# A change to a kernel

A Trainium2 kernel in Tile for eight cores. Each change is traced through the code before it is run; then its result is given, and at the end why.

## The inputs

From the reference program:

~~~python
kernel_name = 'mk_macaron_d2_jaxref_r4_8c5c6d'
~~~

The reference program's inputs, by name, type and shape, before any split over the cores:

~~~text
L0_attn_x: bfloat16 [8, 512, 256]
L0_attn_wq: bfloat16 [256, 256]
L0_attn_wk: bfloat16 [256, 256]
L0_attn_wv: bfloat16 [256, 256]
L0_attn_in_proj_w: bfloat16 [768, 256]
L0_attn_in_proj_b: bfloat16 [768]
L0_attn_out_w: bfloat16 [256, 256]
L0_attn_out_b: bfloat16 [256]
L0_ffn_Wg: bfloat16 [256, 8]
L0_ffn_W1: bfloat16 [8, 256, 1024]
L0_ffn_b1: bfloat16 [8, 1024]
L0_ffn_W2: bfloat16 [8, 1024, 256]
L0_ffn_b2: bfloat16 [8, 256]
L1_attn_w_q: bfloat16 [16, 256, 64]
L1_attn_w_k: bfloat16 [16, 256, 64]
L1_attn_w_v: bfloat16 [16, 256, 64]
L1_attn_w_o: bfloat16 [1024, 256]
L1_ffn_gate_w: bfloat16 [16, 256]
L1_ffn_w1: bfloat16 [16, 256, 128]
L1_ffn_w2: bfloat16 [16, 128, 256]
L1_ffn_w3: bfloat16 [16, 256, 128]
L1_ffn_ws1: bfloat16 [256, 256]
L1_ffn_ws2: bfloat16 [256, 256]
L1_ffn_ws3: bfloat16 [256, 256]
~~~

## The kernel

This version passes the check below. Parts that the changes do not touch are left out, as marked.

~~~python
import numpy as np
from concourse import mybir
import concourse.bass as bass
F32 = mybir.dt.float32
F16 = mybir.dt.float16
BF = mybir.dt.bfloat16
ALU = mybir.AluOpType
ACTF = mybir.ActivationFunctionType
AX = mybir.AxisListType
PE = mybir.EngineType.PE
def input_shard_spec():
    return {"L0_attn_x": (("core_a", "core_b", "hbm"), None, None)}
def _tables():
    i = np.arange(128, dtype=np.float32)
    theta = (np.float32(10000.0) ** (np.float32(-2.0) * (i - np.float32(1.0)) / np.float32(256))).astype(np.float32)
    ang = (theta[:, None] * np.arange(512, dtype=np.float32)[None, :]).astype(np.float32)
    cos = np.cos(ang.astype(np.float64)).astype(np.float32)
    sin = np.sin(ang.astype(np.float64)).astype(np.float32)
    r, c = np.arange(64), np.arange(128)
    big = np.float32(-60000.0)
    pA, mA = np.zeros((128, 2, 128), np.float32), np.zeros((128, 2, 128), np.float32)
    for t in range(2):
# ... lines 23 to 26 left out
    mB = np.where((r[:, None] == 63) | (r[None, :] > r[:, None]), big, 0.0).astype(np.float32)
    pB, mB = np.concatenate([pB, pB], 0), np.concatenate([mB, mB], 0)
    return cos, np.concatenate([sin, -sin], 1), np.eye(128, dtype=np.float32), pA.reshape(128, 256), pB, mA.reshape(128, 256), mB
class K:
    def __init__(self, tc, ins, outs):
        self.tc, self.nc, self.ins, self.out = tc, tc.nc, ins, outs[0]
    def load_first(self):
        nc, cp, ins = self.nc, self.cp, self.ins
        x_in = ins["L0_attn_x"]
        xbf = self.hq.tile([128, 4, 256], BF, name="xbf", tag="h4")
# ... lines 37 to 39 left out
        cos, sin, eye, pA, pB, mA, mB = _tables()
# ... lines 41 to 45 left out
        self.idh = cp.tile([128, 128], F16, name="idh")
        self.idb = cp.tile([128, 128], BF, name="idb")
        self.id8 = cp.tile([8, 8], F32, name="id8")
        self.blk = cp.tile([128, 128], BF, name="blk")
        self.sel8 = cp.tile([128, 8], F32, name="sel8")
        nc.gpsimd.dma_start(out=self.idh[:], in_=self.t["eye"][:])
        nc.gpsimd.dma_start(out=self.idb[:], in_=self.t["eye"][:])
        self.wg = cp.tile([128, 2, 8], BF, name="wg")
        nc.scalar.dma_start(out=self.wg[:], in_=ins["L0_ffn_Wg"].rearrange("(k p) e -> p k e", p=128))
        b1n = self.hq.tile([64, 128], BF, name="b1n", tag="h5")
# ... lines 56 to 59 left out
        self.mhalf = cp.tile([128, 4], F32, name="mhalf")
        nc.vector.memset(self.mhalf[:], -0.5)
        self.ones_b = cp.tile([128, 128], BF, name="ones_b")
        nc.vector.memset(self.ones_b[:], 1.0)
        self.ones_f = cp.tile([128, 128], F32, name="ones_f")
        nc.vector.memset(self.ones_f[:], 1.0)
        self.w1 = [self.hq.tile([128, 2, 2, 1024], BF, name="w1", tag="a%d" % j) for j in range(4)]
        self.w2 = self.bw.tile([128, 8, 8, 256], BF, name="w2", tag="w2")
        self.b2 = cp.tile([8, 256], BF, name="b2")
        for e in range(4):
            nc.sync.dma_start(out=self.w1[e // 2][:, e % 2], in_=ins["L0_ffn_W1"][e].rearrange("(k p) f -> p k f", p=128))
        self.x = cp.tile([128, 4, 256], F32, name="x")
        for i in range(4):
            nc.vector.tensor_copy(self.x[:, i, :], xbf[:, i, :])
        self.b1T = cp.tile([128, 64], F32, name="b1T")
        ps = self.pt.tile([128, 1024], BF, name="psb1", tag="T")
        nc.tensor.transpose(ps[:, 0:64], b1n[:], self.idb[0:64, 0:64])
        nc.vector.tensor_copy(self.b1T[:], ps[:, 0:64])
    def load_dma2(self, after):
        nc, cp, ins = self.nc, self.cp, self.ins
        for e in range(4, 8):
            d = nc.sync.dma_start(out=self.w1[e // 2][:, e % 2], in_=ins["L0_ffn_W1"][e].rearrange("(k p) f -> p k f", p=128))
            if e == 4:
                self.tc.add_manual_dep(d.ins, after.ins.name, mybir.DependencyInfo(mybir.DependencyClass.Sync, mybir.DependencyReason.DATA),
                                       reason="loads start behind the score exchange")
        nc.sync.dma_start(out=self.b2[:], in_=ins["L0_ffn_b2"][:, :])
        self.cos = cp.tile([128, 512], F32, name="cos")
        self.sin = cp.tile([128, 2, 512], F32, name="sin")
        self.pA = cp.tile([128, 2, 128], BF, name="pA")
        self.pB = cp.tile([128, 64], BF, name="pB")
        self.mA = cp.tile([128, 2, 128], BF, name="mA")
        self.mB = cp.tile([128, 64], BF, name="mB")
# ... lines 92 to 97 left out
        self.va = cp.tile([128, 4, 16, 32], F16, name="va")
        nc.gpsimd.memset(self.va[:], 0.0)
        self.hm = cp.tile([128, 2], F32, name="hm")
        nc.gpsimd.dma_start(out=self.hm[:], in_=self.t["hm"][:])
        self.wn = wn = {}
        for n in ("wq", "wk", "wv"):
            wn[n] = self.sp.tile([128, 2, 256], BF, name="n" + n)
            nc.sync.dma_start(out=wn[n][:], in_=ins["L0_attn_" + n].rearrange("(p two) i -> p two i", two=2))
        self.ipn = self.sp.tile([128, 6, 256], BF, name="ipn")
        nc.sync.dma_start(out=self.ipn[:], in_=ins["L0_attn_in_proj_w"].rearrange("(m p) i -> p m i", p=128))
        self.own = self.sp.tile([128, 2, 256], BF, name="own")
        nc.sync.dma_start(out=self.own[:], in_=ins["L0_attn_out_w"].rearrange("(m p) i -> p m i", p=128))
        self.bn = self.sp.tile([1, 2, 256], BF, name="bn")
        nc.sync.dma_start(out=self.bn.rearrange("p a d -> p (a d)")[:], in_=ins["L0_attn_in_proj_b"][0:512].unsqueeze(0))
        self.vb = cp.tile([1, 256], BF, name="vb")
        nc.sync.dma_start(out=self.vb[:], in_=ins["L0_attn_in_proj_b"][512:768].unsqueeze(0))
        self.ob = cp.tile([1, 256], BF, name="ob")
# ... lines 115 to 117 left out
        self.gwn = self.sp.tile([16, 256], BF, name="gwn")
# ... lines 119 to 127 left out
        self.selL = cp.tile([128, 16, 64], BF, name="selL")
        self.selB = cp.tile([128, 16, 128], BF, name="selB")
        nc.gpsimd.dma_start(out=self.selL[:], in_=tl.rearrange("p (s c) -> p s c", s=16))
        nc.gpsimd.dma_start(out=self.selB[:], in_=tb.rearrange("p (s c) -> p s c", s=16))
    def reload_w1(self):
        nc, ins = self.nc, self.ins
        self.w1 = [self.bw.tile([128, 2, 2, 1024], BF, name="w1", tag="h%d" % j) for j in range(4)]
        for e in range(8):
            nc.sync.dma_start(out=self.w1[e // 2][:, e % 2], in_=ins["L0_ffn_W1"][e].rearrange("(k p) f -> p k f", p=128))
    def load_ffn1(self):
        nc, ins = self.nc, self.ins
        F = [self.bw.tile([128, 4096], BF, name="fw", tag="h%d" % j) for j in range(4)]
# ... lines 140 to 151 left out
    def load_attn1(self):
        nc, ins = self.nc, self.ins
        A = self.bw.tile([128, 16384], BF, name="aww", tag="w2")
        self.aw = {}
        for i, n in enumerate(("q", "k", "v")):
            t = A[:, 2048 * i:2048 * (i + 1)].rearrange("p (k h c) -> p k h c", k=2, c=64)
            for dk in range(2):
                nc.sync.dma_start(out=t[:, dk], in_=ins["L1_attn_w_" + n][:, dk * 128:(dk + 1) * 128, :].rearrange("h p c -> p h c"))
            self.aw[n] = t
        self.awo = A[:, 6144:8192].rearrange("p (k d) -> p k d", d=256)
        nc.sync.dma_start(out=self.awo, in_=ins["L1_attn_w_o"].rearrange("(k p) d -> p k d", p=128))
    def prep_attn0(self):
        nc, cp = self.nc, self.cp
        self.wT = {}
        owp = self.sp.tile([128, 2, 16, 32], BF, name="owp")
        nc.vector.memset(owp[:], 0.0)
        nc.gpsimd.tensor_copy(owp[:, :, :, 0:16], self.own.rearrange("p m (h d) -> p m h d", d=16)[:])
        for n in ("wq", "wk", "wv"):
            ps = self.pt.tile([128, 2, 2, 128], BF, name="psw", tag="T")
            for dk in range(2):
                for eo in range(2):
                    nc.tensor.transpose(ps[:, dk, eo, :], self.wn[n][:, eo, dk * 128:(dk + 1) * 128], self.idb[:])
            t = cp.tile([128, 2, 2, 128], BF, name="T" + n)
            nc.vector.tensor_copy(t[:], ps[:])
            self.wT[n] = t
            yield
        for qi, n in enumerate(("q", "k")):
            t = cp.tile([128, 2, 16, 32], BF, name="ip" + n)
            nc.vector.memset(t[:], 0.0)
            ps = self.pt.tile([128, 2, 2, 128], BF, name="psw", tag="T")
            for eo in range(2):
                for m in range(2):
                    nc.tensor.transpose(ps[:, eo, m, :], self.ipn[:, 2 * qi + m, eo::2], self.idb[:])
            nc.vector.tensor_scalar(out=t[:, :, :, 0:16], in0=ps.rearrange("p e m (h d) -> p e (m h) d", d=16)[:],
                                    scalar1=0.25 if n == "q" else 1.0, scalar2=None, op0=ALU.mult)
            self.wT["ip" + n] = t
            yield
        t = cp.tile([128, 2, 256], BF, name="ipv")
        ps = self.pt.tile([128, 2, 2, 128], BF, name="psw", tag="T")
        for eo in range(2):
            for m in range(2):
                nc.tensor.transpose(ps[:, eo, m, :], self.ipn[:, 4 + m, eo::2], self.idb[:])
        nc.vector.tensor_copy(t[:], ps.rearrange("p e m o -> p e (m o)")[:])
        self.wT["ipv"] = t
        yield
        t = cp.tile([128, 4, 256], BF, name="owT")
        ps = self.pt.tile([128, 4, 2, 128], BF, name="psw2", tag="T")
        for g in range(4):
            for m in range(2):
                nc.tensor.transpose(ps[:, g, m, :], owp.rearrange("p m h d -> p m (h d)")[:, m, g * 128:(g + 1) * 128], self.idb[:])
        nc.vector.tensor_copy(t[:], ps.rearrange("p g m o -> p g (m o)")[:])
        self.wT["ow"] = t
        yield
        self.brow = cp.tile([1, 2, 16, 32], BF, name="brow")
        nc.vector.memset(self.brow[:], 0.0)
        for a in range(2):
            nc.vector.tensor_scalar(out=self.brow[:, a, :, 0:16], in0=self.bn.rearrange("p a (h d) -> p a h d", d=16)[:, a], scalar1=0.25 if a == 0 else 1.0,
                                    scalar2=None, op0=ALU.mult)
        nc.vector.memset(self.brow[:, 1, :, 16:17], 1.0)
        yield
        self.gwT = cp.tile([128, 2, 16], BF, name="gwT")
        ps = self.pt.tile([128, 2, 16], BF, name="psg", tag="T")
        for dk in range(2):
            nc.tensor.transpose(ps[:, dk, :], self.gwn[:, dk * 128:(dk + 1) * 128], self.idb[0:16, 0:16])
        nc.vector.tensor_copy(self.gwT[:], ps[:])
    def ln_hl(self, lo=True, keep=False, sp=None, xhT=None):
        nc, sp = self.nc, sp or self.sp
        xn = sp.tile([128, 4, 256], F32, name="xn", tag="xn") if lo or keep else None
        xh = sp.tile([128, 4, 256], F16, name="xh", tag="xh")
        if xhT is None:
            xhT = sp.tile([128, 2, 512], F16, name="xhT", tag="xhT")
        st = sp.tile([128, 4, 6], F32, name="st", tag="st")
        mv = sp.tile([128, 4, 2], F32, name="mv", tag="mv")
        ve = sp.tile([128, 4], F32, name="ve", tag="ve")
        rs = sp.tile([128, 4], F32, name="rs", tag="rs")
        nb = sp.tile([128, 4], F32, name="nb", tag="nb")
        if lo:
            xl = sp.tile([128, 4, 256], F16, name="xl", tag="xl")
            xlT = sp.tile([128, 2, 512], F16, name="xlT", tag="xlT")
# ... lines 231 to 236 left out
        for i in range(4):
# ... lines 238 to 240 left out
            ps = self.pt.tile([128, 2, 128], F16, name="psxh", tag="T")
# ... lines 242 to 247 left out
        if lo:
            for i in range(4):
                nc.vector.tensor_tensor(out=xl[:, i, :], in0=xn[:, i, :], in1=xh[:, i, :], op=ALU.subtract)
                ps = self.pt.tile([128, 2, 128], F16, name="psxl", tag="T")
# ... lines 252 to 256 left out
    def topk(self, xhT, xlT, res):
        nc, sp, tc = self.nc, self.sp, self.tc
        pk = self.pk
        zl = pk.tile([8, 512], F32, name="zl", tag="K")
# ... lines 261 to 265 left out
        ST = sp.tile([8, 512], F32, name="ST", tag="ST")
        nc.scalar.activation(ST[:], zl[:], ACTF.Tanh, scale=0.5)
        nc.vector.tensor_scalar(out=ST[:], in0=ST[:], scalar1=0.5, scalar2=0.5, op0=ALU.mult, op1=ALU.add)
        Sm = sp.tile([128, 32], F32, name="Sm", tag="Sm")
# ... lines 270 to 276 left out
        Sp = pk.tile([128, 4, 8], F32, name="Sp", tag="K")
        for i in range(4):
            nc.tensor.transpose(Sp[:, i, :], ST[:, i * 128:(i + 1) * 128], self.id8[:])
        S = sp.tile([128, 4, 8], F32, name="S", tag="S")
        nc.vector.tensor_copy(S[:], Sp[:])
        thr = sp.tile([128, 1], F32, name="thr", tag="thr")
# ... lines 283 to 285 left out
        NIT = 24
        for it in range(NIT):
            cmp = sp.tile([128, 256], BF, name="cmp", tag="cmp")
            cn = sp.tile([128, 1], BF, name="cn", tag="cn")
# ... lines 290 to 293 left out
            tot = pk.tile([128, 1], F32, name="tot", tag="K")
            nc.tensor.matmul(tot[:], lhsT=self.blk[:], rhs=cn[:], start=True, stop=True)
            u = sp.tile([128, 1], F32, name="u", tag="u")
            last = it == NIT - 1
# ... lines 298 to 301 left out
        t8 = sp.tile([128, 8], F32, name="t8", tag="t8")
        nc.vector.tensor_scalar(out=t8[:], in0=self.sel8[:], scalar1=thr[:, 0:1], scalar2=None, op0=ALU.mult)
        tb = pk.tile([128, 8], F32, name="tb", tag="K")
        nc.tensor.matmul(tb[:], lhsT=self.ones_f[:], rhs=t8[:], start=True, stop=True)
        tbs = sp.tile([128, 8], F32, name="tbs", tag="tbs")
        nc.vector.tensor_copy(tbs[:], tb[:])
        coef = sp.tile([128, 4, 8], F32, name="coef", tag="coef")
        nc.vector.tensor_tensor(out=coef[:], in0=S[:], in1=tbs.unsqueeze(1).to_broadcast([128, 4, 8]), op=ALU.is_ge)
        nc.vector.scalar_tensor_tensor(out=coef[:], in0=coef[:], scalar=0.5, in1=S[:], op0=ALU.mult, op1=ALU.mult)
        coefh = sp.tile([128, 4, 8], F16, name="coefh", tag="coefh")
        nc.vector.tensor_copy(coefh[:], coef[:])
        yield
        ctp = pk.tile([8, 4, 128], F16, name="ctp", tag="K")
        for i in range(4):
            nc.tensor.transpose(ctp[:, i, :], coefh[:, i, :], self.idh[:])
        cT = sp.tile([8, 4, 128], F16, name="cT", tag="cT")
# ... lines 318 to 320 left out
    def ffn0(self, first):
        nc, sp, tc = self.nc, self.sp, self.tc
        with tc.psum_pool(name="pt", bufs=2, reuse_waits="tile") as self.pt, tc.psum_pool(name="pk", bufs=1, reuse_waits="tile") as self.pk, \
                tc.psum_pool(name="ph", bufs=3, reuse_waits="tile") as ph, tc.psum_pool(name="po", bufs=2, reuse_waits="tile") as po:
            if first:
                self.load_first()
            else:
# ... lines 328 to 332 left out
            blk = 0
            prep = self.prep_attn0() if first else None
            psn = lambda shape, dt, name: ph.tile(shape, dt, name=name, tag="H")
            pipes = []
            def w2tile(i):
                psb = self.pk.tile([128, 256], F32, name="psb", tag="K")
                nc.tensor.matmul(psb[:], lhsT=res["cT"][:, i, :], rhs=self.b2[:], start=True, stop=True)
                for e in range(8):
                    ps = (po.tile([128, 256], F32, name="pso", tag="O") if e % 2 or first else ph.tile([128, 256], F32, name="pso", tag="H"))
                    for m in range(8):
                        nc.tensor.matmul(ps[:], lhsT=hs[e][:, m, i * 128:(i + 1) * 128], rhs=self.w2[:, e, m, :], start=m == 0, stop=m == 7)
                    if e == 0:
                        nc.vector.tensor_tensor(out=self.x[:, i, :], in0=psb[:], in1=self.x[:, i, :], op=ALU.add)
                    nc.vector.scalar_tensor_tensor(out=self.x[:, i, :], in0=ps[:], scalar=res["coef"][:, i, e:e + 1], in1=self.x[:, i, :],
                                                   op0=ALU.mult, op1=ALU.add)
                    if first and i == 0:
                        next(prep, None)
                    elif first and e > 1:
                        if e < 7 or i == 3:
                            next(pipes[-1], None)
                    elif len(pipes) > 1:
                        next(pipes[-2], None)
                if first:
                    g = self.pipe(i, psn if i < 3 else None)
                    next(g)
                    if i == 3:
                        next(pipes[-1], None)
                    pipes.append(g)
            E = mybir.EngineType
            with tc.manual_schedule(engines={PE, E.SP, E.DVE, E.Pool} if first else {PE}):
                for e in range(8):
                    h = (self.bw if first and e < 4 else self.hq).tile([128, 8, 512], BF, name="h%d" % e, tag=("h%d" if first or e > 3 else "a%d") % e)
                    for m in range(8):
                        ps = ph.tile([128, 512], F32, name="psh", tag="H")
# ... lines 367 to 369 left out
                        blk += 1
                        if blk in (2, 8) or (blk >= 13 and blk % 2):
                            next(tk, None)
                        if first and blk == 16:
                            self.load_dma2(self.cmp0)
                    hs.append(h)
                for _ in tk:
                    pass
                if not first:
                    self.load_ffn1()
                w2tile(0)
            with tc.manual_schedule(engines={PE}):
                if first:
                    for _ in prep:
                        pass
                    tc.keep_in_program_order(nc.scalar.preload_act_table_set("natural_log_exp_and_others"))
                    self.setup_attn0()
                for i in range(1, 4):
                    w2tile(i)
            if first:
                self.pipe3 = pipes[-1]
    def setup_attn0(self):
        ap, hq = self.ap, self.hq
        self.qh, self.ql, self.kk = (hq.tile([128, 2, 4, 512], F16, name=n, tag="a%d" % j) for j, n in enumerate(("qh", "ql", "kk")))
        om = hq.tile([128, 2, 2048], F16, name="om", tag="a3")
        self.oT = om[:, 0].rearrange("p (g t) -> p g t", g=4)
        self.Ms = om[:, 1].rearrange("p (g i c) -> p g i c", g=4, i=4)
        self.nc.gpsimd.memset(om[:, 1], 0.0)
    def pipe(self, i, psn):
        nc, sp, ap = self.nc, self.sp, self.ap
        t = slice(i * 128, (i + 1) * 128)
        T = lambda shape, dt, n: ap.tile(shape, dt, name=n, tag=n)
        st, mv, ve, rs, nb = (T([128, w], F32, "L" + n) for n, w in (("st", 6), ("mv", 2), ("ve", 1), ("rs", 1), ("nb", 1)))
        tt = sp.tile([128, 4, 2, 128], F32, name="tt", tag="xn")
        tv = sp.tile([128, 2, 2, 128], F32, name="tv", tag="xh")
        tx = sp.tile([128, 2, 2, 128], F32, name="tx", tag="xl")
# ... lines 406 to 414 left out
        yield
        psn = psn or self.psn3
        xT = T([128, 2, 2, 128], F16, "LxT")
        for a, src in enumerate((xh, xl)):
            ps = psn([128, 2, 128], F16, "psxT")
            for dk in range(2):
                nc.tensor.transpose(ps[:, dk, :], src[:, dk * 128:(dk + 1) * 128], self.idh[:])
# ... lines 422 to 424 left out
        for n in ("wq", "wk", "wv"):
            ps = psn([128, 2, 128], F32, "psr")
            terms = [(a, dk) for a in range(2 if n != "wv" else 1) for dk in range(2)]
            for eo in range(2):
                for c, (a, dk) in enumerate(terms):
                    nc.tensor.matmul(ps[:, eo, :], lhsT=self.wT[n][:, dk, eo, :], rhs=xT[:, a, dk, :], start=c == 0, stop=c == len(terms) - 1)
            t1, t2 = {"wq": (tt[:, 0], tt[:, 1]), "wk": (tt[:, 2], tt[:, 3]), "wv": (tv[:, 0], tv[:, 1])}[n]
            cosb = self.cos[:, t].unsqueeze(1).to_broadcast([128, 2, 128])
            if n == "wv":
                vf = tx[:, 1]
                nc.scalar.copy(vf, ps[:])
                nc.gpsimd.tensor_tensor(out=t1, in0=vf, in1=cosb, op=ALU.mult)
                for eo in range(2):
                    nc.gpsimd.tensor_tensor(out=t2[:, eo, :], in0=vf[:, 1 - eo, :], in1=self.sin[:, eo, t], op=ALU.mult)
                yv = T([128, 2, 128], F16, "yv")
                nc.gpsimd.tensor_tensor(out=yv[:], in0=t1, in1=t2, op=ALU.add)
                y[n] = (yv,)
            else:
                yf, yh, yl = T([128, 2, 128], F32, "yf" + n), T([128, 2, 128], BF, "yh" + n), T([128, 2, 128], BF, "yl" + n)
                nc.vector.tensor_tensor(out=t1, in0=ps[:], in1=cosb, op=ALU.mult)
                for eo in range(2):
                    nc.vector.tensor_tensor(out=t2[:, eo, :], in0=ps[:, 1 - eo, :], in1=self.sin[:, eo, t], op=ALU.mult)
                (nc.vector if i == 3 else nc.gpsimd).tensor_tensor(out=yf[:], in0=t1, in1=t2, op=ALU.add)
                nc.scalar.copy(yh[:], yf[:])
# ... lines 449 to 451 left out
        for a, (n, src) in enumerate((("q", "wq"), ("k", "wk"))):
            w = self.wT["ip" + n].rearrange("p e h d -> p e (h d)")
            ps = psn([128, 4, 128], F32, "psq")
            br = self.brow.rearrange("p a h d -> p a (h d)")
            for g in range(4):
                c = 0
                for s in y[src]:
                    for eo in range(2):
                        nc.tensor.matmul(ps[:, g, :], lhsT=w[:, eo, g * 128:(g + 1) * 128], rhs=s[:, eo, :], start=c == 0, stop=False)
                        c += 1
                nc.tensor.matmul(ps[:, g, :], lhsT=br[:, a, g * 128:(g + 1) * 128], rhs=self.ones_b[0:1, :], start=False, stop=True)
            if n == "k":
                nc.scalar.copy(self.kk[:, 0, :, t], ps[:])
                nc.vector.tensor_tensor(out=self.kk[:, 1, :, t], in0=ps[:], in1=self.kk[:, 0, :, t], op=ALU.subtract)
            else:
                th, tl = T([128, 4, 128], F16, "th"), T([128, 4, 128], F16, "tl")
                nc.scalar.copy(th[:], ps[:])
                for x in range(2):
                    if i == 3 and x == 1:
                        nc.vector.tensor_scalar(out=self.qh[:, x, :, t], in0=th[:], scalar1=self.hm[:, x:x + 1], scalar2=None, op0=ALU.mult)
                    else:
                        nc.scalar.activation(self.qh[:, x, :, t], ps[:], ACTF.Identity, scale=self.hm[:, x:x + 1])
                nc.vector.tensor_tensor(out=tl[:], in0=ps[:], in1=th[:], op=ALU.subtract)
                for x in range(2):
                    (nc.vector if i == 3 else nc.gpsimd).tensor_scalar(out=self.ql[:, x, :, t], in0=tl[:], scalar1=self.hm[:, x:x + 1], scalar2=None, op0=ALU.mult)
            if n == "q":
                yield
        ps = psn([128, 256], F32, "psv")
        for eo in range(2):
            nc.tensor.matmul(ps[:], lhsT=y["wv"][0][:, eo, :], rhs=self.wT["ipv"][:, eo, :], start=eo == 0, stop=False)
        nc.tensor.matmul(ps[:], lhsT=self.ones_b[0:1, :], rhs=self.vb[:], start=False, stop=True)
        nc.scalar.copy(self.va[:, i, :, 0:16], ps.rearrange("p (h d) -> p h d", d=16)[:])
        yield
    def attn0(self):
        nc, sp, ap, tc = self.nc, self.sp, self.ap, self.tc
        self.reload_w1()
        va, oT, Ms = self.va, self.oT, self.Ms
        qh, ql = [self.qh[:, x] for x in range(2)], [self.ql[:, x] for x in range(2)]
        kh, kl = self.kk[:, 0], self.kk[:, 1]
        with tc.psum_pool(name="pa", bufs=3, reuse_waits="tile") as pa, tc.psum_pool(name="pb2", bufs=1, reuse_waits="tile") as pb:
            nps = [0]
            def psn3(shape, dt, name):
                nps[0] += 1
                return pb.tile(shape, dt, name=name, tag=("po", "pl")[nps[0] % 2])
            self.psn3 = psn3
            def mtile(g, i, x):
                N = (i + 1) * 128
                ps = pa.tile([128, 2, 512], F32, name="psm", tag="A")
                for a in range(2):
                    r = slice(64 * a, 64 * a + 64)
                    nc.tensor.matmul(ps[:, a, 0:N], lhsT=qh[x][r, g, i * 128:(i + 1) * 128], rhs=kh[r, g, 0:N], start=True, stop=True)
                for t in range(2):
                    for a in range(2):
                        r = slice(64 * a, 64 * a + 64)
                        c0 = i * 128 + 64 * t
                        nc.tensor.matmul(ps[:, a, c0:c0 + 64], lhsT=self.mA[r, t, :], rhs=self.mB[r, :], start=False, stop=True, skip_group_check=True)
                c0 = 32 * x + 16
                nc.vector.tensor_reduce(out=Ms[:, g, i, c0:c0 + 65:64], in_=ps[:, :, 0:N], axis=AX.X, op=ALU.max, negate=True)
                if i == 3 and x == 1:
                    pend_end.append([g, 2])
            def maxend(g):
                mt = pa.tile([128, 2, 1024], F16, name="mt", tag="A")
                for i in range(4):
                    nc.tensor.transpose(mt[:, 0, i * 128:(i + 1) * 128], Ms[:, g, i, :], self.idh[:])
                for x in range(2):
                    nc.vector.scalar_tensor_tensor(out=ql[x][:, g, :], in0=mt[:, 0, 0:512], scalar=self.hm[:, x:x + 1], in1=ql[x][:, g, :], op0=ALU.mult, op1=ALU.add)
            acc = {}
            def pv(g, kt, Ps):
                q0 = kt * 128
                if kt == 0:
                    acc[g] = (pb.tile([128, 512], F32, name="po", tag="po"), pb.tile([128, 512], F32, name="pl", tag="pl"))
                po, pl = acc[g]
                for t, lh in ((po, None), (pl, self.ones_b[:, 0:32])):
                    for j in range(4):
                        r = slice(32 * j, 32 * j + 32)
                        nc.tensor.matmul(t[r, q0:512], lhsT=va[:, kt, g * 4 + j, :] if lh is None else lh, rhs=Ps[j % 2][:, j // 2, q0:512],
                                         start=kt == 0, stop=kt == 3, tile_position=(0, 32 * j), skip_group_check=True)
                if kt == 3:
                    R = ap.tile([128, 512], F32, name="R", tag="R")
# ... lines 531 to 533 left out
            def ptile(g, kt, jj):
                q0 = kt * 128
                ps = pa.tile([128, 2, 512], F32, name="pss", tag="A")
                for n, (kt_, qt_) in enumerate(((kh, qh[jj]), (kl, qh[jj]), (kh, ql[jj]))):
                    for a in range(2):
                        r = slice(64 * a, 64 * a + 64)
                        nc.tensor.matmul(ps[:, a, q0:512], lhsT=kt_[r, g, q0:q0 + 128], rhs=qt_[r, g, q0:512],
                                         start=n == 0, stop=n == 2)
                for t in range(2):
                    for a in range(2):
                        r = slice(64 * a, 64 * a + 64)
                        c0 = q0 + 64 * t
                        nc.tensor.matmul(ps[:, a, c0:c0 + 64], lhsT=self.pA[r, t, :], rhs=self.pB[r, :], start=False, stop=True, skip_group_check=True)
                P = self.hq.tile([128, 2, 512], BF, name="P", tag="h%d" % (4 + nP[0] % 4))
                nP[0] += 1
                nc.scalar.activation(P[:, :, q0:512], ps[:, :, q0:512], ACTF.Exp)
                return P
            pend_end = []
            early = [(g, i, jj) for i in range(3) for g in range(2) for jj in range(2)]
            mlist = [(g, 3, jj) for g in range(2) for jj in range(2)] + [(g, i, jj) for g in range(2, 4) for i in range(4) for jj in range(2)]
            nP = [0]
            plist = [(g, kt, jj) for g in range(4) for kt in range(4) for jj in range(2)]
            def nextm():
                if mlist:
                    mtile(*mlist.pop(0))
                for e in pend_end:
                    e[1] -= 1
                if pend_end and (pend_end[0][1] <= 0):
                    maxend(pend_end.pop(0)[0])
            with tc.manual_schedule(engines={PE}):
                for k, m in enumerate(early):
                    mtile(*m)
                    if k >= 2:
                        next(self.pipe3, None)
                for _ in self.pipe3:
                    pass
                for n in range(4):
                    nextm()
                prev, cur = None, []
                for n, (g, kt, jj) in enumerate(plist):
                    cur.append(ptile(g, kt, jj))
                    nextm()
                    if jj == 1:
                        if prev is not None:
                            pv(*prev)
                        prev, cur = (g, kt, cur), []
                pv(*prev)
        with tc.psum_pool(name="pz", bufs=2, reuse_waits="tile") as pz:
            for i in range(4):
                ps = pz.tile([128, 256], F32, name="psx", tag="Z")
                for g in range(4):
                    nc.tensor.matmul(ps[:], lhsT=oT[:, g, i * 128:(i + 1) * 128], rhs=self.wT["ow"][:, g, :], start=g == 0, stop=False)
                nc.tensor.matmul(ps[:], lhsT=self.ones_b[0:1, :], rhs=self.ob[:], start=False, stop=True)
                nc.vector.tensor_tensor(out=self.x[:, i, :], in0=ps[:], in1=self.x[:, i, :], op=ALU.add)
    def ffn1(self, last=False, xT=None):
        nc, sp, fp, tc = self.nc, self.sp, self.fp, self.tc
        with tc.psum_pool(name="pt", bufs=1 if last else 2, reuse_waits="tile") as self.pt, tc.psum_pool(name="pf", bufs=2, reuse_waits="tile") as pf, \
                tc.psum_pool(name="py", bufs=1, reuse_waits="tile") as py:
            self.ffn1_body(pf, py, last, xT)
    def ffn1_last(self, pf, py, xT, cbc, order, gate_exp):
        nc, fp, tc = self.nc, self.fp, self.tc
        for pi, (i0, i1) in enumerate(((0, 3), (3, 4))):
            T = (i1 - i0) * 128
            t = slice(128 * i0, 128 * i1)
            yp = py.tile([128, 2 - pi, 512], F32, name="yp", tag="Y%d" % pi)
            pend = []
            def second(n, a2, w2):
                for i in range(i1 - i0):
                    nc.tensor.matmul(yp[:, i // 2, (i % 2) * 256:(i % 2) * 256 + 256], lhsT=a2[:, i * 128:(i + 1) * 128], rhs=w2,
                                     start=n == 0 and i % 2 == 0, stop=n == len(order) - 1, skip_group_check=True)
            for n, (kind, e) in enumerate(order):
                p1 = pf.tile([128, T], F32, name="p1", tag="P1")
                p3 = pf.tile([128, T], F32, name="p3", tag="P3")
# ... lines 607 to 610 left out
                sg = fp.tile([128, T], BF, name="sgh", tag="sg")
                with tc.issue_after(gate_exp.ins):
                    nc.scalar.activation(sg[:], p1[:], ACTF.Silu)
                a = fp.tile([128, T], BF, name="ah", tag="a")
                nc.vector.tensor_tensor(out=a[:], in0=p3[:], in1=sg[:], op=ALU.mult)
                if kind == "e":
                    a2 = fp.tile([128, T], BF, name="a2h", tag="a2")
# ... lines 618 to 621 left out
                if len(pend) > 8:
                    second(*pend.pop(0))
            for p in pend:
                second(*p)
            xo = self.op.tile([128, 2 * T], BF, name="xo%d" % pi)
            nc.vector.scalar_tensor_tensor(out=xo[:], in0=yp.rearrange("p a b -> p (a b)")[:, 0:2 * T], scalar=0.5,
                                           in1=self.x.rearrange("p i d -> p (i d)")[:, 256 * i0:256 * i1], op0=ALU.mult, op1=ALU.add)
            every = self.op.tile([128, 8, 2 * T], BF, name="every%d" % pi)
# ... lines 630 to 633 left out
            for r in range(8):
                (nc.scalar if r % 2 and pi else nc.sync).dma_start(out=self.out[r, t].rearrange("(i p) d -> p i d", p=128),
                                                                   in_=every[:, r, :].rearrange("p (i d) -> p i d", d=256))
    def ffn1_body(self, pf, py, last, xT):
# ... lines 638 to 641 left out
        zl = self.pt.tile([128, 4, 16], F32, name="zl1", tag="T")
# ... lines 643 to 645 left out
        T = lambda n, sh=[128, 4, 16], dt=F32: sp.tile(sh, dt, name=n, tag=n)
# ... lines 647 to 674 left out
        ctp = self.pt.tile([16, 4, 128], BF, name="ctp1", tag="T")
# ... lines 676 to 679 left out
        cd = self.dp.tile([16, 512], BF, name="cd", tag="cd")
        nc.sync.dma_start(out=cd[:], in_=cT[:])
        cbc = self.cbp.tile([128, 16, 512], BF, name="cbc", tag="cbc")
# ... lines 683 to 685 left out
        def second(n, a2, w2):
            for i in range(4):
                nc.tensor.matmul(ypa[:, i // 2, (i % 2) * 256:(i % 2) * 256 + 256], lhsT=a2[:, i * 128:(i + 1) * 128], rhs=w2,
                                 start=n == 0 and i % 2 == 0, stop=n == len(order) - 1, skip_group_check=True)
# ... lines 690 to 692 left out
        ypa = py.tile([128, 2, 512], F32, name="ypa", tag="Y")
        pend = []
        for n, (kind, e) in enumerate(order):
            p1 = pf.tile([128, 512], F32, name="p1", tag="P1")
            p3 = pf.tile([128, 512], F32, name="p3", tag="P3")
# ... lines 698 to 703 left out
            sg = fp.tile([128, 512], BF, name="sg", tag="sg")
            with tc.issue_after(gate_exp.ins):
                nc.scalar.activation(sg[:], p1[:], ACTF.Silu)
            a = fp.tile([128, 512], BF, name="a", tag="a")
            nc.vector.tensor_tensor(out=a[:], in0=p3[:], in1=sg[:], op=ALU.mult)
            if kind == "e":
                a2 = fp.tile([128, 512], BF, name="a2", tag="a2")
# ... lines 711 to 720 left out
    def attn1(self):
        nc, sp, ap, tc = self.nc, self.sp, self.ap, self.tc
        aw = {n: self.aw[n].rearrange("p k h c -> p k (h c)") for n in ("q", "k", "v")}
        xs = ap.tile([128, 4, 256], F32, name="xs")
        qk = {n: ap.tile([128, 8, 512], BF, name="a1" + n) for n in ("q", "k")}
        v = ap.tile([128, 4, 1024], BF, name="a1v")
        zT = ap.tile([128, 8, 512], BF, name="zT")
        cnt = ap.tile([128, 2, 2], F32, name="cnt")
        flag = ap.tile([1, 1], mybir.dt.int32, name="flag")
# ... lines 730 to 733 left out
        with tc.psum_pool(name="pa", bufs=2, reuse_waits="tile") as pa, tc.psum_pool(name="pl", bufs=1, reuse_waits="tile") as pb, \
                tc.psum_pool(name="pz", bufs=3, reuse_waits="tile") as pz:
            pls = pb.tile([128, 2, 128], F32, name="pls")
            pos, Ps, acc = {}, {}, {}
            def proj(n, m):
                ps = pz.tile([128, 512], F32, name="psq1", tag="po")
                for dk in range(2):
                    nc.tensor.matmul(ps[:], lhsT=aw[n][:, dk, m * 128:(m + 1) * 128], rhs=xT[:, dk, :], start=dk == 0, stop=dk == 1)
                (nc.scalar.copy if m == 0 and n == "k" else nc.vector.tensor_copy)(qk[n][:, m, :], ps[:])
            def vproj(c, i):
                ps = pz.tile([128, 512], F32, name="psv1", tag="po")
                for dk in range(2):
                    nc.tensor.matmul(ps[:], lhsT=xT[:, dk, i * 128:(i + 1) * 128], rhs=aw["v"][:, dk, c * 512:(c + 1) * 512], start=dk == 0, stop=dk == 1)
                nc.vector.tensor_copy(v[:, i, c * 512:(c + 1) * 512], ps[:])
            def score(n):
                hp, kt = n // 4, n % 4
                ps = pa.tile([128, 2, 512], F32, name="pss1", tag="A")
# ... lines 751 to 753 left out
                P = self.Pp.tile([128, 2, 512], BF, name="P", tag="P")
                nc.scalar.activation(P[:], ps[:], ACTF.Exp, scale=0.125)
                Ps[n] = P
                if kt == 1:
                    acc[hp] = self.Ap.tile([128, 2, 512], BF, name="acc", tag="acc")
# ... lines 759 to 761 left out
            def pv(n):
                hp, kt = n // 4, n % 4
                if kt == 0:
                    pos[hp] = pz.tile([128, 512], F32, name="po1", tag="po")
                P = Ps.pop(n)
                for j in range(2):
                    r = slice(64 * j, 64 * j + 64)
                    h = hp * 2 + j
                    nc.tensor.matmul(pos[hp][r, :], lhsT=v[:, kt, h * 64:(h + 1) * 64], rhs=P[:, j, :], start=kt == 0, stop=kt == 3,
                                     tile_position=(0, 64 * j), skip_group_check=True)
                if kt == 3:
                    nc.vector.tensor_copy(zT[:, hp, :], pos[hp][:])
            def lsum(hp):
                for c in range(4):
                    for j in range(2):
                        nc.tensor.matmul(pls[64 * j:64 * j + 64, hp // 4, :], lhsT=self.selL[:, 4 * c + hp % 4, :], rhs=acc[hp][:, j, c * 128:(c + 1) * 128],
                                         start=hp == 0 and c == 0, stop=hp % 4 == 3 and c == 3, tile_position=(0, 64 * j), skip_group_check=True)
            def norm(hf):
                Rb = ap.tile([128, 128], BF, name="Rb%d" % hf)
                g = ap.tile([128, 128], BF, name="g%d" % hf)
# ... lines 782 to 785 left out
                for s4 in range(4):
                    hp = hf * 4 + s4
                    ps = pz.tile([128, 512], F32, name="prb", tag="po")
# ... lines 789 to 813 left out
            pc = pz.tile([1, 4], F32, name="pc", tag="po")
            nc.tensor.matmul(pc[:], lhsT=self.ones_f[:, 0:1], rhs=cnt.rearrange("p a b -> p (a b)")[:], start=True, stop=True)
            cs = ap.tile([1, 1], F32, name="cs")
# ... lines 817 to 832 left out
    def outproj(self, pz, zT, xs):
        nc = self.nc
        for i in range(4):
            ps = pz.tile([128, 256], F32, name="psz", tag="Z")
            for m in range(8):
                nc.tensor.matmul(ps[:], lhsT=zT[:, m, i * 128:(i + 1) * 128], rhs=self.awo[:, m, :], start=m == 0, stop=m == 7)
            nc.vector.tensor_tensor(out=self.x[:, i, :], in0=ps[:], in1=xs[:, i, :], op=ALU.add)
    def attn1_max(self, qk, v, zT):
        nc, tc = self.nc, self.tc
        q, k, z = (t.rearrange("p m t -> p (m t)") for t in (qk["q"], qk["k"], zT))
        with tc.psum_pool(name="fs", bufs=2) as fs, tc.psum_pool(name="ft", bufs=2) as ft, tc.psum_pool(name="fo", bufs=2) as fo, tc.sbuf_pool(name="fb", bufs=2) as fb:
            with tc.For_i(0, 8, 1) as hp:
                for j in range(2):
                    r = slice(64 * j, 64 * j + 64)
                    qb = fb.tile([64, 512], BF, name="fq", tag="q")
                    kb = fb.tile([64, 512], BF, name="fk", tag="k")
                    vb = fb.tile([128, 4, 64], BF, name="fv", tag="v")
                    zb = fb.tile([64, 512], BF, name="fz", tag="z")
# ... lines 851 to 853 left out
                    for i in range(4):
                        ps = fs.tile([128, 512], F32, name="fps", tag="S")
                        nc.tensor.matmul(ps[:], lhsT=qb[:, i * 128:(i + 1) * 128], rhs=kb[:], start=True, stop=True)
                        m = fb.tile([128, 1], F32, name="fm", tag="m")
                        nc.vector.tensor_reduce(out=m[:], in_=ps[:], axis=AX.X, op=ALU.max)
                        nc.vector.tensor_scalar(out=m[:], in0=m[:], scalar1=-0.125, scalar2=None, op0=ALU.mult)
                        P = fb.tile([128, 512], BF, name="fP", tag="P")
                        l = fb.tile([128, 1], F32, name="fl", tag="l")
# ... lines 862 to 864 left out
                        pt = ft.tile([128, 4, 128], BF, name="fpt", tag="T")
                        for kt in range(4):
                            nc.tensor.transpose(pt[:, kt, :], P[:, kt * 128:(kt + 1) * 128], self.idb[:])
                        PT = fb.tile([128, 4, 128], BF, name="fPT", tag="PT")
                        nc.vector.tensor_copy(PT[:], pt[:])
                        po = fo.tile([64, 128], F32, name="fpo", tag="O")
# ... lines 871 to 874 left out
    def run(self):
        tc, nc = self.tc, self.nc
        with tc.sbuf_pool(name="cp", bufs=1) as self.cp, tc.sbuf_pool(name="sp", bufs=1) as self.sp, \
                tc.tile_pool(name="dp", bufs=1, space=bass.MemoryType.DRAM) as self.dp:
            self.ev = self.cp.tile([128, 8, 32], F32, name="ev")
            with tc.sbuf_pool(name="bw", bufs=1, reuse_waits="tile") as self.bw:
                self.layers()
    def layers(self):
            tc, nc = self.tc, self.nc
            if True:
                with tc.sbuf_pool(name="hq", bufs=1, reuse_waits="tile") as self.hq:
                    with tc.sbuf_pool(name="ap0", bufs=1, reuse_waits="tile") as self.ap:
                        self.ffn0(True)
                        self.attn0()
                    self.ffn0(False)
            with tc.sbuf_pool(name="cb", bufs=1, reuse_waits="tile") as self.cbp, tc.sbuf_pool(name="fp", bufs=6, reuse_waits="tile") as self.fp:
                self.ffn1()
                self.load_attn1()
            with tc.sbuf_pool(name="ap1", bufs=1, reuse_waits="tile") as self.ap, tc.sbuf_pool(name="Pp1", bufs=6, reuse_waits="tile") as self.Pp, \
                    tc.sbuf_pool(name="Ap1", bufs=2, reuse_waits="tile") as self.Ap:
                xT = self.attn1()
            with tc.sbuf_pool(name="cb2", bufs=1, reuse_waits="tile") as self.cbp, tc.sbuf_pool(name="fp2", bufs=10, reuse_waits="tile") as self.fp, \
                    tc.sbuf_pool(name="og", bufs=1, reuse_waits="tile") as self.op:
                self.ffn1(True, xT)
def kernel(tc, ins, outs):
    K(tc, ins, outs).run()
~~~

## The check

Each version is built for the chip and then run in the instruction-level simulator with its race detector on. The run must end, and the outputs must be finite and agree with the reference within bounds. A version can fail by a data race, a semaphore race, a deadlock, NaN or inf, wrong values, a read of memory that it has not written, or a refusal by the build. The simulator fills memory that was never written with NaN and refuses most reads of bytes that still belong to an earlier tile. Tile gives a tile its slot at its first write; tiles of one tag take their slots in the order in which the code first writes them, while other ready work may be reordered; a deadlock over slots is found when the kernel is built.

## Change 1, to the kernel above

~~~diff
--- before.py
+++ after.py
@@ -334,6 +334,7 @@
             prep = self.prep_attn0() if first else None
             psn = lambda shape, dt, name: ph.tile(shape, dt, name=name, tag="H")
             pipes = []
+            ml = [[(g, i, x) for g in range(4) for x in range(2)] for i in range(2)]
             def w2tile(i):
                 psb = self.pk.tile([128, 256], F32, name="psb", tag="K")
                 nc.tensor.matmul(psb[:], lhsT=res["cT"][:, i, :], rhs=self.b2[:], start=True, stop=True)
@@ -352,6 +353,12 @@
                             next(pipes[-1], None)
                     elif len(pipes) > 1:
                         next(pipes[-2], None)
+                    if first and (i == 2 and e > 3 or i == 3 and e > 2):
+                        for _ in range(2):
+                            q = ml[0] if i == 2 or e == 2 else ml[1]
+                            if q:
+                                m = q.pop(0)
+                                self.mtile(*m, psn([128, 2, 256], F32, "psm"))
                 if first:
                     g = self.pipe(i, psn if i < 3 else None)
                     next(g)
@@ -454,12 +461,13 @@
             ps = psn([128, 4, 128], F32, "psq")
             br = self.brow.rearrange("p a h d -> p a (h d)")
             for g in range(4):
+                nc.tensor.matmul(ps[:, g, :], lhsT=br[:, a, g * 128:(g + 1) * 128], rhs=self.ones_b[0:1, :], start=g == 0, stop=False, skip_group_check=True)
+            for g in range(4):
                 c = 0
                 for s in y[src]:
                     for eo in range(2):
-                        nc.tensor.matmul(ps[:, g, :], lhsT=w[:, eo, g * 128:(g + 1) * 128], rhs=s[:, eo, :], start=c == 0, stop=False)
                         c += 1
-                nc.tensor.matmul(ps[:, g, :], lhsT=br[:, a, g * 128:(g + 1) * 128], rhs=self.ones_b[0:1, :], start=False, stop=True)
+                        nc.tensor.matmul(ps[:, g, :], lhsT=w[:, eo, g * 128:(g + 1) * 128], rhs=s[:, eo, :], start=False, stop=c == 4, skip_group_check=True)
             if n == "k":
                 nc.scalar.copy(self.kk[:, 0, :, t], ps[:])
                 nc.vector.tensor_tensor(out=self.kk[:, 1, :, t], in0=ps[:], in1=self.kk[:, 0, :, t], op=ALU.subtract)
@@ -482,6 +490,19 @@
         nc.tensor.matmul(ps[:], lhsT=self.ones_b[0:1, :], rhs=self.vb[:], start=False, stop=True)
         nc.scalar.copy(self.va[:, i, :, 0:16], ps.rearrange("p (h d) -> p h d", d=16)[:])
         yield
+    def mtile(self, g, i, x, ps):
+        nc = self.nc
+        N = (i + 1) * 128
+        for a in range(2):
+            r = slice(64 * a, 64 * a + 64)
+            nc.tensor.matmul(ps[:, a, 0:N], lhsT=self.qh[r, x, g, i * 128:(i + 1) * 128], rhs=self.kk[r, 0, g, 0:N], start=bool(a == 0 or ps.shape[2] == 512), stop=True, skip_group_check=True)
+        for t in range(2):
+            for a in range(2):
+                r = slice(64 * a, 64 * a + 64)
+                c0 = i * 128 + 64 * t
+                nc.tensor.matmul(ps[:, a, c0:c0 + 64], lhsT=self.mA[r, t, :], rhs=self.mB[r, :], start=False, stop=True, skip_group_check=True)
+        c0 = 32 * x + 16
+        nc.vector.tensor_reduce(out=self.Ms[:, g, i, c0:c0 + 65:64], in_=ps[:, :, 0:N], axis=AX.X, op=ALU.max, negate=True)
     def attn0(self):
         nc, sp, ap, tc = self.nc, self.sp, self.ap, self.tc
         self.reload_w1()
@@ -495,18 +516,7 @@
                 return pb.tile(shape, dt, name=name, tag=("po", "pl")[nps[0] % 2])
             self.psn3 = psn3
             def mtile(g, i, x):
-                N = (i + 1) * 128
-                ps = pa.tile([128, 2, 512], F32, name="psm", tag="A")
-                for a in range(2):
-                    r = slice(64 * a, 64 * a + 64)
-                    nc.tensor.matmul(ps[:, a, 0:N], lhsT=qh[x][r, g, i * 128:(i + 1) * 128], rhs=kh[r, g, 0:N], start=True, stop=True)
-                for t in range(2):
-                    for a in range(2):
-                        r = slice(64 * a, 64 * a + 64)
-                        c0 = i * 128 + 64 * t
-                        nc.tensor.matmul(ps[:, a, c0:c0 + 64], lhsT=self.mA[r, t, :], rhs=self.mB[r, :], start=False, stop=True, skip_group_check=True)
-                c0 = 32 * x + 16
-                nc.vector.tensor_reduce(out=Ms[:, g, i, c0:c0 + 65:64], in_=ps[:, :, 0:N], axis=AX.X, op=ALU.max, negate=True)
+                self.mtile(g, i, x, pa.tile([128, 2, 512], F32, name="psm", tag="A"))
                 if i == 3 and x == 1:
                     pend_end.append([g, 2])
             def maxend(g):
@@ -549,8 +559,8 @@
                 nc.scalar.activation(P[:, :, q0:512], ps[:, :, q0:512], ACTF.Exp)
                 return P
             pend_end = []
-            early = [(g, i, jj) for i in range(3) for g in range(2) for jj in range(2)]
-            mlist = [(g, 3, jj) for g in range(2) for jj in range(2)] + [(g, i, jj) for g in range(2, 4) for i in range(4) for jj in range(2)]
+            early = [(g, 2, jj) for g in range(4) for jj in range(2)]
+            mlist = [(g, 3, jj) for g in range(4) for jj in range(2)]
             nP = [0]
             plist = [(g, kt, jj) for g in range(4) for kt in range(4) for jj in range(2)]
             def nextm():
@@ -567,8 +577,9 @@
                         next(self.pipe3, None)
                 for _ in self.pipe3:
                     pass
-                for n in range(4):
+                for n in range(2):
                     nextm()
+                maxend(pend_end.pop(0)[0])
                 prev, cur = None, []
                 for n, (g, kt, jj) in enumerate(plist):
                     cur.append(ptile(g, kt, jj))
~~~

### Trace

1. The hunks in diff order.
 - `ml` in `ffn0`: two lists of eight (g, i, x), for i=0 and i=1.
 - `w2tile`: when `first`, at i=2 with e>3 or i=3 with e>2, up to two calls of `self.mtile` on `psn([128, 2, 256], F32, "psm")`, which comes from pool `ph`, tag "H".
 - `pipe`: the four bias matmuls (`br`) of `psq` go first, with start only at g=0. The weight matmuls then accumulate.
 - New method `mtile`: score matmuls, mask matmuls and a VectorE max into `Ms`, for either tile shape.
 - `attn0`: the local `mtile` calls the method with a [128, 2, 512] tile from `pa`.
 - `early` becomes i=2 for all g, `mlist` becomes i=3 for all g. Two `nextm` calls, then one explicit `maxend`.

2. `ml` and its consumption. At i=2, e=4..7 gives 4 trips × 2 = 8 pops, which is all of `ml[0]`. At i=3, e=3..7 gives 10 attempts; `q = ml[0] if i == 2 or e == 2 else ml[1]` selects `ml[1]`, whose eight entries go at e=3..6, and e=7 finds an empty list. Together with 8 early and 8 in `mlist`, that is 32 of 4·4·2 = 32 (g, i, x). No entry is lost or repeated.

3. Are `qh`, `kk` and `Ms` there before the first new read? `setup_attn0` runs before `w2tile(1)`, so the names exist. An i=0 entry reads `kk[r, 0, g, 0:128]` and `qh` columns 0..127, which pipe 0 writes. Pipe 0 is created at the end of `w2tile(0)`, advanced once there by `next(g)`, then at e=2..6 of `w2tile(1)`, five times, and twice more by `next(pipes[-2])` at e=0 and e=1 of `w2tile(2)`. For i=1, pipe 1 is created after `w2tile(1)` and gets five advances at e=2..6 of `w2tile(2)` and two more at e=0 and e=1 of `w2tile(3)`. The yields in the left-out lines of `pipe` cannot be counted. The printed ones are one before the transposes, one after the q stage and one at the end. Even pipe 0 is read only from e=4 of `w2tile(2)`, after all of these advances, so no fault shows here. `Ms` is zeroed by `gpsimd.memset(om[:, 1], 0.0)`, and Tile orders the later VectorE write behind it.

4. The `psq` hunk. The tile [128, 4, 128] F32 is 4·128·4 = 2048 B, one bank. The g=0 bias matmul has start and clears the bits of the bank over all four quadrants (M=128). For g=1..3, start=False meets clear bits in disjoint columns and overwrites. Weight matmuls then add over set bits. This is the Trainium skill's idiom for groups sharing a bank ("PSUM — Partial Sum Buffer"): first_mm only on the first matmul there. `c += 1` now precedes the matmul, so `stop=c == 4` is on the fourth term if `y[src]` holds two entries; the assignment for wq and wk is left out, and stop has no effect on hardware. Could the bias and the weights come from distinct row tiles? The bias has K=1 at partition 0 and the weights K=128 cover all rows, so they share row group 0 and cannot be two separate row tiles side by side. Values close.

5. The accumulate flags in `mtile` with the small tile. [128, 2, 256] F32 is 2·256·4 = 2048 B: both halves a=0 (bytes 0..1023) and a=1 (1024..2047) are in one bank. `start=bool(a == 0 or ps.shape[2] == 512)` gives start for a=0 only. Then a=1 finds clear bits and overwrites. Masks at c0 = i·128 + 64t reach column 256 at most for i=1, t=1, inside the half. They add over set bits. The reduce reads `ps[:, :, 0:N]` with N=128 or 256, all written. So the numbers would be right if the writes were serial.

6. Are those writes serial? For a=0, `r = slice(0, 64)`: lhsT and rhs start at partition 0, K=64. For a=1, `r = slice(64, 128)`: they start at partition 64. The row position follows the operands' start partition, so these are two row tiles, rows 0..63 and 64..127, each writing all 128 output partitions.

 First trip, (0, 0, 0): matmul a=0 writes columns 0..127 of half 0, and the next TensorE instruction a=1 writes columns 0..127 of half 1, same bank, same four quadrants. The mask loop then alternates a=0, a=1, a=0, a=1 with 64 columns each, again in the same bank.

 Does anything wait between them? Both are on TensorE, and no other engine's instruction or semaphore stands between. The Trainium skill's TensorE page says matmuls on different row groups run concurrently, with starts about 4 ns apart. Its PSUM page says that different row tiles may not access one bank at the same time, and that two such writes into one bank × quadrant raise the collision from 4 fp32 columns up; here it is 64 to 256. Completion in program order does not help, since the streams overlap in time.

 Does Tile serialize them? Its bank tracker keeps two engines apart, but two TensorE instructions get queue order only, which suffices except across row tiles. That is exactly this case.

7. The old form, for contrast. `pa.tile([128, 2, 512], F32)` is 4096 B, so a=0 and a=1 sat in two banks, as they still do for the calls inside `attn0`. `ptile` does likewise. `pv` uses column tiles with K=128, disjoint partitions. So the passing code's separation by bank is lost only for the new 256-wide tiles. Middle trip (2, 0, 1) and last trip (3, 1, 1) repeat the pattern: for i=1, 256-column streams from both row tiles overlap in one bank.

8. `attn0` order. Eight early calls take i=2; k≥2 advances `pipe3`, then it is exhausted before i=3 is needed. Two `nextm` calls take (0,3,0) and (0,3,1); the second appends [0, 2] and decrements to 1, so `pend_end` holds one entry for `maxend(pend_end.pop(0)[0])`. (1,3,1) is popped at n=1 and `maxend(1)` follows at n=2, before g=1's ptiles at n=8. g=2 and g=3 end by n=4 and n=6. `ql` is updated before use. Slots: "H" has three buffers, each `psm` tile released by its VectorE reduce, and TensorE holds no cycle with it; no deadlock shows.

9. Weighing. The flags, indices, counts and orders come out consistent. One fault stands: in every small `mtile`, consecutive matmuls of row tiles 0 and 64 write one PSUM bank with nothing ordering them, met first at `w2tile(2)`, e=4, on every schedule. The forecast is a PSUM bank conflict reported by the race detector before any value is compared.

Verdict before the run: it fails with a data race (chance of passing: 6 in 100).

### Result

The version failed with a data race.

~~~text
concourse.bass_interp.WorkerRaceCondition: Worker process crashed during simulation: 1 (exit code 1), 2 (exit code 1), 3 (exit code 1), 4 (exit code 1), 5 (exit code 1), 6 (exit code 1), 7 (exit code 1), 8 (exit code 1)
Worker 1 raised bass_rust.PsumBankConflict: PSUM bank conflict (core 0): PE WRITE(psm_1266) and the earlier PE WRITE(psm_1266) both use PSUM bank 3, partitions 0-31, and nothing orders them: the earlier instruction is PE instruction #929 and engine PE is only synchronized with PE instructions through #895. PSUM collision: two Tensor Engine matmuls from different row tiles (stationary operands at SBUF partitions 0 and 64, tiling mode 64x128) write the same PSUM bank quadrant (partitions 0-127 and 0-127) without ordering. The PE array runs different row tiles of one tiling mode concurrently; on  [cut]
Prior Instruction I-1267 :  PE Matmult out=[dt.float32@psm_1266_set:[[512, 128], [1, 128]]] in=[dt.float16@kk_969_set:[[4096, 64], [1, 128]], dt.float16@qh_967_set:[[4096, 64], [1, 128]]] start_tensor_calc=True stop_tensor_calc=True tile_size=(64, 128) tile_position=(0, 0) ldweights=False  layer=timed_kernel
Current Instruction I-1268 :  PE Matmult out=[dt.float32@psm_1266_set+256:[[512, 128], [1, 128]]] in=[dt.float16@kk_969_set+262144:[[4096, 64], [1, 128]], dt.float16@qh_967_set+262144:[[4096, 64], [1, 128]]] start_tensor_calc=False stop_tensor_calc=True tile_size=(64, 128) tile_position=(64, 0) ldweights=False  layer=timed_kernel
Prior Instruction Traceback:
File "kernel.py", line 911, in kernel
K(tc, ins, outs).run()
File "kernel.py", line 892, in run
self.layers()
File "kernel.py", line 898, in layers
self.ffn0(True)
File "kernel.py", line 395, in ffn0
w2tile(i)
~~~

## Trying a fix

Step 6 names this fault: I-1267 (stationary at partition 0) and I-1268 (partition 64, offset +256) are the two score matmuls of psm_1266, both in bank 3. PE #929 is unordered, since synchronization reaches only #895. Each row tile needs its own bank.

~~~diff
--- before.py
+++ after.py
@@ -359,5 +359,5 @@
                             if q:
                                 m = q.pop(0)
-                                self.mtile(*m, psn([128, 2, 256], F32, "psm"))
+                                self.mtile(*m, psn([128, 256], F32, "psm"), psn([128, 256], F32, "psm"))
                 if first:
                     g = self.pipe(i, psn if i < 3 else None)
@@ -491,17 +491,22 @@
         nc.scalar.copy(self.va[:, i, :, 0:16], ps.rearrange("p (h d) -> p h d", d=16)[:])
         yield
-    def mtile(self, g, i, x, ps):
+    def mtile(self, g, i, x, ps, hi=None):
         nc = self.nc
         N = (i + 1) * 128
+        half = (ps[:, 0, :], ps[:, 1, :]) if hi is None else (ps, hi)
         for a in range(2):
             r = slice(64 * a, 64 * a + 64)
-            nc.tensor.matmul(ps[:, a, 0:N], lhsT=self.qh[r, x, g, i * 128:(i + 1) * 128], rhs=self.kk[r, 0, g, 0:N], start=bool(a == 0 or ps.shape[2] == 512), stop=True, skip_group_check=True)
+            nc.tensor.matmul(half[a][:, 0:N], lhsT=self.qh[r, x, g, i * 128:(i + 1) * 128], rhs=self.kk[r, 0, g, 0:N], start=True, stop=True, skip_group_check=True)
         for t in range(2):
             for a in range(2):
                 r = slice(64 * a, 64 * a + 64)
                 c0 = i * 128 + 64 * t
-                nc.tensor.matmul(ps[:, a, c0:c0 + 64], lhsT=self.mA[r, t, :], rhs=self.mB[r, :], start=False, stop=True, skip_group_check=True)
+                nc.tensor.matmul(half[a][:, c0:c0 + 64], lhsT=self.mA[r, t, :], rhs=self.mB[r, :], start=False, stop=True, skip_group_check=True)
         c0 = 32 * x + 16
-        nc.vector.tensor_reduce(out=self.Ms[:, g, i, c0:c0 + 65:64], in_=ps[:, :, 0:N], axis=AX.X, op=ALU.max, negate=True)
+        if hi is None:
+            nc.vector.tensor_reduce(out=self.Ms[:, g, i, c0:c0 + 65:64], in_=ps[:, :, 0:N], axis=AX.X, op=ALU.max, negate=True)
+        else:
+            for a in range(2):
+                nc.vector.tensor_reduce(out=self.Ms[:, g, i, c0 + 64 * a:c0 + 64 * a + 1], in_=half[a][:, 0:N], axis=AX.X, op=ALU.max, negate=True)
     def attn0(self):
         nc, sp, ap, tc = self.nc, self.sp, self.ap, self.tc
~~~

Each early call now takes two tiles of tag "H", so row tiles 0 and 64 write two banks, and each has its own start. The banks stay 2+1+3+2 = 8. Both tiles of a pair are live at once, which three slots hold, and each is freed by its own reduce, so no slot cycle shows. The reordered `psq` bias or the earlier reads could hide a second fault, but the recount of the pipe advances supports them. Chance of passing: 85 in 100.

The patched version passed the check.

The run confirms that separate banks cure the conflict and that three "H" slots suffice; the patched version was not run on a chip. It keeps the early calls, but each now holds two of three "H" slots and takes two reduces. The forecast's "the recount of the pipe advances supports them" rests on yields in left-out lines, and it bears only on the early reads, not on the `psq` order. "Each row tile needs its own bank" is stricter than the rule: an order between the writes would also do. The pass covers the `psq` order and the early reads together; no run tested either alone.

## Why change 1 failed

The deciding rule is on the Trainium skill's PSUM page: different row tiles may not write one bank at the same time, and software must order them. Tile gives two TensorE instructions queue order only.

Before the change, the [128, 2, 512] tile put a=0 and a=1 in separate banks, so no order between them was needed.

A chip is harmed too: the skill measured error 1004 for such writes at four or more fp32 columns, and here there are 64 to 256.

The trace in hindsight. Step 6 decided it, and step 7 named the earlier protection correctly. Step 5 rightly kept the values conditional on serial writes. Step 3 could not count the yields of `pipe`, and step 4 left the length of `y[src]` open; the first run stopped before settling the new order's values. The patched version still reads i=0 from e=4 of `w2tile(2)` and keeps the `psq` and `attn0` hunks, so it passes with those in the simulator.

To carry over. When a PSUM tile written by matmuls with operands at partitions 0 and 64 is shrunk, recount its bytes: if both halves now fall in one 2 KiB bank and nothing orders the writes of the two row tiles to the same quadrants, they can collide. Give each row tile its own PSUM tile, or order the writes.
